# A change to a kernel

A Trainium2 kernel in raw Bass. Each change is traced through the code before it is run; then its result is given, and at the end why.

## The inputs

From the reference program:

~~~python
kernel_name = 'mk_xattn_ffn_d2_seqx_r4_46dfd6'
~~~

The reference program's inputs, by name, type and shape:

~~~text
x: float32 [2, 1024, 256]
ctx_768: float32 [2, 77, 192]
L0_xattn_Wq: float32 [256, 1024]
L0_xattn_Wk: float32 [192, 1024]
L0_xattn_Wv: float32 [192, 1024]
L0_xattn_Wo: float32 [1024, 256]
L0_xattn_bo: float32 [256]
L0_xattn_q_down: float32 [256, 32]
L0_xattn_q_up: float32 [32, 1024]
L0_xattn_q_alpha: float32 [1]
L0_xattn_k_down: float32 [192, 32]
L0_xattn_k_up: float32 [32, 1024]
L0_xattn_k_alpha: float32 [1]
L0_xattn_v_down: float32 [192, 32]
L0_xattn_v_up: float32 [32, 1024]
L0_xattn_v_alpha: float32 [1]
L0_xattn_o_down: float32 [1024, 32]
L0_xattn_o_up: float32 [32, 256]
L0_xattn_o_alpha: float32 [1]
L0_xattn_Wk_ipa: float32 [192, 1024]
L0_xattn_Wv_ipa: float32 [192, 1024]
L0_ffn_Wr1: float32 [256, 64]
L0_ffn_br1: float32 [64]
L0_ffn_Wr2: float32 [64, 8]
L0_ffn_br2: float32 [8]
L0_ffn_Ws1: float32 [256, 1024]
L0_ffn_bs1: float32 [1024]
L0_ffn_Ws2: float32 [1024, 256]
L0_ffn_bs2: float32 [256]
L0_ffn_We1: float32 [8, 256, 1024]
L0_ffn_be1: float32 [8, 1024]
L0_ffn_We2: float32 [8, 1024, 256]
L0_ffn_be2: float32 [8, 256]
L1_xattn_Wq: float32 [256, 256]
L1_xattn_bq: float32 [256]
L1_xattn_Wk: float32 [256, 192]
L1_xattn_bk: float32 [256]
L1_xattn_Wv: float32 [256, 192]
L1_xattn_bv: float32 [256]
L1_xattn_Wo: float32 [256, 256]
L1_xattn_bo: float32 [256]
L1_ffn_router_w: float32 [256, 8]
L1_ffn_w_in: float32 [8, 256, 256]
L1_ffn_b_in: float32 [8, 256]
L1_ffn_w_out: float32 [8, 256, 256]
L1_ffn_b_out: float32 [8, 256]
~~~

## The kernel

This version passes the check below. Parts that the changes do not touch are left out, as marked.

~~~python
import math
from contextlib import ExitStack
import concourse.bass as bass
from concourse import mybir
FP = mybir.dt.float32
FR = mybir.dt.float32r
I32 = mybir.dt.int32
ALU = mybir.AluOpType
ACT = mybir.ActivationFunctionType
AX = mybir.AxisListType
P = 128
NB, SEQ, D = 2, 1024, 256
# ... lines 13 to 84 left out
def wait(eng, sem, value):
    if not isinstance(value, int) or value > 0:
        eng.wait_ge(sem, value)
# ... lines 88 to 658 left out
def attention(nc, ctx, g, L, sem, after, deviation, opening, ahead=None):
# ... lines 660 to 1005 left out
    g.ident, g.before, g.ones = sb("ident", [P, P]), sb("before", [P, P]), sb("ones", [P, P])
# ... lines 1007 to 1060 left out
        self.ex, self.sh, self.pro, self.pro2, self.eq, self.tmp, self.far, self.both = (many() for _ in range(8))
        self.mx, self.sm, self.inv, self.p1, self.p2, self.i1, self.i2 = (each() for _ in range(7))
class Ahead:
    AGGREGATED = {7: (0, 4), 8: (4, 8), 10: (8, 10), 14: (10, 14)}
    EARLY = 4
    def __init__(self, nc, ctx, g, m, L, w, sem, retired):
        self.nc, self.g, self.m, self.w, self.sem, self.retired = nc, g, m, w, sem, retired
        T, RT = "ah_", Last.RT
# ... lines 1069 to 1086 left out
        self.s_xn_last = sem(T + "last_xn")
        self.s_w1d, self.s_w2d = ([sem(f"{T}{n}_loaded{q}") for q in range(2)] for n in ("w1", "w2"))
    def rows(self, t):
        if t < Last.RT:
            return self.m.xn[:, t, 0:D]
        return self.later_rows[:, t - Last.RT, :] if t < NT - 2 else self.last_rows[:, t - NT + 2, :]
    def results(self, ps_s, ps_x):
        RT = Last.RT
        four = [ps_s[:, q].rearrange("p (k t) -> p k t", k=DK) for q in range(2)]
        self.parts = ((four[0], 0, 4), (four[1], 4, 8), (four[0][:, :, 0:(RT - 8) * P], 8, RT))
        self.ps_l = ps_x[:, 0:RT * E].rearrange("p (t e) -> p t e", e=E)
    def sync(self, sp):
        sp.dma_start(self.router, self.w["r"]).then_inc(self.s_w, 16)
        for e in range(2):
            sp.dma_start(self.w1s[:, e, :], self.w["w1"][e]).then_inc(self.s_w1d[e], 16)
            sp.dma_start(self.w2s[:, e, :], self.w["w2"][e]).then_inc(self.s_w2d[e], 16)
    def transposes(self, pe, s_exp):
        pe.wait_ge(self.s_xn, Last.RT)
        for i, (to, t0, t1) in enumerate(self.parts):
            if i < 2:
                pe.wait_ge(s_exp, NT - 1 + i)
            else:
                pe.wait_ge(self.s_xf, 1)
            for k in range(DK):
                for t in range(t0, t1):
                    last = self.nc.tensor.transpose(to[:, k, (t - t0) * P:(t - t0 + 1) * P], self.rows(t)[:, k * P:(k + 1) * P],
                                                    self.g.ident[:])
            last.then_inc(self.s_t, 1)
    def logits(self, pe, part, s_xlo):
        if not part:
            pe.wait_ge(self.s_w, 16)
            pe.wait_ge(s_xlo, NT)
            pe.wait_ge(self.s_xf, 1)
        else:
            pe.wait_ge(self.s_xf, 3)
        for t in range(self.EARLY) if not part else range(self.EARLY, Last.RT):
            for k in range(DK):
                last = self.nc.tensor.matmul(self.ps_l[:, t, :], self.xf[:, k, t * P:(t + 1) * P], self.router[:, k, :],
                                             start=k == 0, stop=k == DK - 1)
        last.then_inc(self.s_lg, 1)
    def scalar(self, act):
        for i, (ps, t0, t1) in enumerate(self.parts):
            act.wait_ge(self.s_t, i + 1)
            self.nc.scalar.copy(self.xf[:, :, t0 * P:t1 * P], ps).then_inc(self.s_xf, 1)
    def normalise(self, eng, on, tiles, made):
        for t in tiles:
            on.tensor_scalar(self.rows(t), self.g.X[:, t, :], self.g.mv[:, t, 0:1], self.g.rstd[:, t:t + 1],
                             ALU.subtract, ALU.mult).then_inc(made, 1)
    def vector(self, dve):
        b, v = self.choice, self.nc.vector
        self.deviation.make(dve, 3)
        self.normalise(dve, v, range(NT - 2, NT), self.s_xn_last)
        dve.wait_ge(self.s_lg, 2)
        self.chain = Chain(self.nc, self.sem, "ah_")
        self.chain.link(dve, v.tensor_reduce(b.mx, self.ps_l, AX.X, ALU.max))
        self.chain.link(dve, v.tensor_tensor(b.sh, self.ps_l, b.mx.to_broadcast([P, b.n, E]), ALU.subtract))
        dve.wait_ge(self.s_xn_last, 2)
    def gpsimd(self, pool, probs, s_aggr):
        gp, d, made, xn = self.nc.gpsimd, self.deviation, self.s_dev, self.s_xn
        pool.wait_ge(s_aggr, 8)
        d.begin_on_gpsimd(pool, 0, made, 0)
        probs(10, 0)
        d.end_on_gpsimd(pool, 0, made, d.BEGIN)
        self.normalise(pool, gp, range(0, 3), xn)
        probs(11, 1)
        self.normalise(pool, gp, range(3, 7), xn)
        probs(12, 0)
        self.normalise(pool, gp, range(7, 8), xn)
        pool.wait_ge(s_aggr, 10)
        d.begin_on_gpsimd(pool, 1, made, d.LINKS)
        probs(13, 1)
        d.end_on_gpsimd(pool, 1, made, d.LINKS + d.BEGIN)
        self.normalise(pool, gp, range(8, Last.RT), xn)
        probs(14, 0)
        for h in self.retired:
            pool.sem_clear(h)
        probs(15, 1)
        pool.wait_ge(s_aggr, 14)
        d.on_gpsimd(pool, 2, made, 2 * d.LINKS)
        self.normalise(pool, gp, range(Last.RT, NT - 2), xn)
# ... lines 1167 to 1173 stand in the diff
    SINGLES = E - 1
    PAIRS = (UNITS - SINGLES) // 2
    TILES = PAIRS + SINGLES
    SLOTS = PAIRS * ST + (SINGLES + 1) * P
    SECOND = TOK + 2 * P
    def __init__(self, nc, ctx, g, m, L, w, sem, ahead):
        self.nc, self.g, self.L, self.w, self.sem, self.ahead = nc, g, L, w, sem, ahead
        T = self.T = "d_"
        sb = lambda name, shape, dt=FP: ctx.enter_context(nc.sbuf_tensor(T + name, shape, dt))
        self.W = DK * L.hid
        C = self.CT * P
        self.xn, self.yo = m.xn, m.yo
        self.xh, self.xl = sb("xh", [P, 2, DK, C], FR), sb("xl", [P, 2, DK, C], FR)
        self.w1h, self.w1l = sb("w1h", [P, E, self.W], FR), sb("w1l", [P, E, self.W], FR)
        self.b1s, self.b2d, self.wt = sb("b1s", [P, E, L.m1]), sb("b2d", [P, self.DT, D]), sb("wt", [P, self.DT, E])
        sb("kept", [P, (ahead.base - nc.sbuf_base) // 4 + 4 * self.W])
        self.w1s, self.w2s = ahead.w1s, ahead.w2s
        self.w2h, self.w2l = sb("w2h", [P, E, self.W], FR), sb("w2l", [P, E, self.W], FR)
        self.b1a, self.b2a = sb("b1_rows", [P, E, L.hid]), sb("b2_rows", [P, E, D])
        self.s_w1d, self.s_w2d = ahead.s_w1d, ahead.s_w2d
        self.s_w1h, self.s_w1l, self.s_w2h, self.s_w2l = (sem(T + n) for n in ("w1_high", "w1_low", "w2_high", "w2_low"))
        self.s_b1, self.s_b, self.s_id = sem(T + "first_biases_loaded"), sem(T + "biases_loaded"), sem(T + "row_numbers")
    def load(self, sp, e):
        q = e % 2
        wait(sp, self.s_w1l, e - 1)
        sp.dma_start(self.w1s[:, q, :], self.w["w1"][e]).then_inc(self.s_w1d[q], 16)
        wait(sp, self.s_w2l, e - 1)
        sp.dma_start(self.w2s[:, q, :], self.w["w2"][e]).then_inc(self.s_w2d[q], 16)
    def high_w1(self, act, e):
        act.wait_ge(self.s_w1d[e % 2], 16 * (e // 2 + 1))
        self.nc.scalar.copy(self.w1h[:, e, :], self.w1s[:, e % 2, :]).then_inc(self.s_w1h, 1)
    def high_w2(self, act, e):
        act.wait_ge(self.s_w2d[e % 2], 16 * (e // 2 + 1))
        self.nc.scalar.copy(self.w2h[:, e, :], self.w2s[:, e % 2, :]).then_inc(self.s_w2h, 1)
    def low_w1(self, dve, e):
        dve.wait_ge(self.s_w1h, e + 1)
        self.nc.vector.tensor_tensor(self.w1l[:, e, :], self.w1s[:, e % 2, :], self.w1h[:, e, :], ALU.subtract).then_inc(self.s_w1l, 1)
    def low_w2(self, dve, e):
        dve.wait_ge(self.s_w2h, e + 1)
        self.nc.vector.tensor_tensor(self.w2l[:, e, :], self.w2s[:, e % 2, :], self.w2h[:, e, :], ALU.subtract).then_inc(self.s_w2l, 1)
    def slots(self, pool, places, chosen):
        gp, c, RT = self.nc.gpsimd, self.numbering, self.RT
        PAIRS, SINGLES = self.PAIRS, self.SINGLES
        link = lambda ins: c.link(pool, ins)
        whole = float(3 << 22)
        (first, second, third), bounds, within = self.sums, self.bounds, self.within
        counts, twice, room, thr, up, down = first[:, :, E // 2:], self.twice, self.room, self.thr, self.up, self.down
        pairs, units = counts[:, 0, :], counts[:, 1, :]
        slot, pro, eq, tmp = self.slot, self.place, self.eq, self.tmp
        link(gp.tensor_scalar(units, places[:, RT, :], 1.0 / P, (P - 1) / (2.0 * P), ALU.mult, ALU.add))
        link(gp.tensor_scalar(units, units, whole, None, ALU.add))
        link(gp.tensor_scalar(units, units, -whole, None, ALU.add))
        link(gp.tensor_scalar(pairs, units, 0.5, -0.25, ALU.mult, ALU.add))
        link(gp.tensor_scalar(pairs, pairs, whole, None, ALU.add))
        link(gp.tensor_scalar(pairs, pairs, -whole, None, ALU.add))
        H = E // 2
        link(gp.tensor_tensor(second[:, :, H:], first[:, :, H:], first[:, :, H - 1:-1], ALU.add))
        link(gp.tensor_tensor(third[:, :, H:], second[:, :, H:], second[:, :, H - 2:-2], ALU.add))
        link(gp.tensor_tensor(bounds[:, 0], third[:, :, H:], third[:, :, H - 4:-4], ALU.add))
        link(gp.tensor_tensor(bounds[:, 1], bounds[:, 0], counts, ALU.subtract))
        link(gp.tensor_scalar(within[:], bounds[:, :, 0, :], float(PAIRS), None, ALU.min))
        gp.tensor_scalar(up[:], bounds[:, 1, 0:1, :], float(ST), None, ALU.mult).then_inc(self.s_up, 1)
        gp.tensor_tensor(room[:], within[:, 0:1, :], within[:, 1:2, :], ALU.subtract).then_inc(self.s_up, 1)
        link(gp.tensor_scalar(twice[:], within[:], -2.0, None, ALU.mult))
        pool.wait_ge(self.s_up, 2)
        gp.tensor_scalar(thr[:], room[:], float(ST), None, ALU.mult).then_inc(self.s_up, 1)
        link(gp.tensor_tensor(twice[:], twice[:], bounds[:, :, 1, :], ALU.add))
        link(gp.tensor_scalar(down[:], twice[:, 1:2, :], -float(P), float(PAIRS * ST + SINGLES * P - 1), ALU.mult, ALU.add))
        pool.wait_ge(self.s_up, 3)
        link(gp.tensor_tensor(down[:], down[:], thr[:], ALU.add))
        row = lambda a: a[:].to_broadcast([P, RT, E])
        at = places[:, 0:RT, :]
        gp.tensor_tensor(eq[:], at, row(thr), ALU.subtract).then_inc(self.s_up, 1)
        gp.tensor_tensor(tmp[:], at, row(up), ALU.add).then_inc(self.s_up, 1)
        link(gp.tensor_tensor(pro[:], row(down), at, ALU.subtract))
        pool.wait_ge(self.s_up, 5)
        gp.tensor_scalar(eq[:], eq[:], 0.0, None, ALU.is_lt).then_inc(self.s_up, 1)
        link(gp.tensor_tensor(tmp[:], tmp[:], pro[:], ALU.subtract))
        pool.wait_ge(self.s_up, 6)
        link(gp.tensor_tensor(tmp[:], tmp[:], eq[:], ALU.mult))
# ... lines 1254 to 1277 left out
    def run(self, out):
        nc, g, L, sem, T, CT, RT, DT = self.nc, self.g, self.L, self.sem, self.T, self.CT, self.RT, self.DT
        REST, FULL = self.REST, RT + self.REST
# ... lines 1281 to 1291 left out
        s_bias, s_bias_x = sem(T + "bias"), sem(T + "bias_added")
# ... lines 1293 to 1298 left out
        b_m1, b_h, b_hh, b_hl, b_m2, b_x = (sem(T + "rest_" + n) for n in ("first", "hidden", "hidden_high", "hidden_low", "second", "added"))
# ... lines 1300 to 1306 left out
        with ExitStack() as ctx:
# ... lines 1308 to 1342 left out
            rest = slice((CT - REST) * P, CT * P)
            bh, bl = (a[:, 1 - DQ, :, rest] for a in (self.xh, self.xl))
            xh, xl = self.xh[:, DQ], self.xl[:, DQ]
            parts = ((slice(RT + REST, RT + REST + 2), ps_d, xh[:, :, 0:2 * P], xl[:, :, 0:2 * P]),
                     (slice(RT, RT + REST), ps_r, bh, bl),
                     (slice(NT - 2, NT), ps_e, xh[:, :, 2 * P:], xl[:, :, 2 * P:]))
            AHEAD = self.AHEAD
            turn = lambda r: r % 2 if r < AHEAD else (TILES + r - AHEAD) % 2
            ps_bh = ps_x
            with nc.Block() as block:
                @block.sync
                def _(sp):
# ... lines 1355 to 1362 left out
                    for n in range(TILES):
# ... lines 1364 to 1372 left out
                        if n == 1:
                            sp.wait_ge(s_bias_x, 1)
# ... lines 1375 to 1382 left out
                    sp.wait_ge(b_x, REST * E)
# ... lines 1384 to 1390 left out
                def _(pe):
# ... lines 1392 to 1420 left out
                        if r == 1:
                            pe.wait_ge(s_sh, 1)
                            pe.wait_ge(s_both, 1)
                            nc.tensor.matmul(ps_c[:, 0:RT, :], g.before[:], c.both, start=True, stop=False)
                            nc.tensor.matmul(ps_c[:, RT, :], g.ones[:], c.both[:, 0, :], start=False, stop=False)
                            for t in range(RT):
                                to = RT - t - (t == 0)
                                last = nc.tensor.matmul(ps_c[:, t + 1:t + 1 + to, :], g.ones[:], c.both[:, t:t + 1, :].to_broadcast([P, to, E]),
                                                        start=False, stop=t == RT - 1)
                            last.then_inc(self.s_ct, 1)
                        if r == 2:
                            pe.wait_ge(self.s_cc, 1)
                        if r == E:
                            pe.wait_ge(s_wt, 1)
                            pe.wait_ge(s_h, M1 * (E - 1))
                            nc.tensor.transpose(ps_w, self.wt[:].rearrange("p t e -> p (t e)"), g.ident[:]).then_inc(s_wtt, 1)
                        if r >= 1:
                            pe.wait_ge(self.s_w2l, r)
                            pe.wait_ge(s_hl, M1 * r)
                            wait(pe, s_x, CT * (r - 2))
                            for a in range(CT):
                                ts = slice(a * P, (a + 1) * P)
                                for m in range(M1):
                                    ds = slice(m * D, (m + 1) * D)
                                    last = product(nc, ps_o[:, 1 - q, a, :], (hh[:, 1 - q, m, ts], hl[:, 1 - q, m, ts]),
                                                   (self.w2h[:, r - 1, ds], self.w2l[:, r - 1, ds]), m == 0, m == M1 - 1)
                                if a % 2 == 1:
                                    last.then_inc(s_m2, 1)
                    pe.wait_ge(s_wtt_sb, 1)
                    pe.wait_ge(self.s_b, 16 * 3)
                    pe.wait_ge(s_x, CT * (E - 1))
                    for a in range(0, DT, 2):
                        o = ps_b if a < REST else ps_o[:, 0, a - REST:a - REST + 2, :]
                        last = nc.tensor.matmul(o, wtt[:], b2d[0:DT * E, a:a + 2, :], start=True, stop=True)
                    last.then_inc(s_bias, 1)
                    weights = lambda a, e, cs: a[:, e, cs].rearrange("p o x -> p (o x)")
                    def first_of_rest(r):
                        q = turn(r)
                        if r == 0:
                            pe.wait_ge(s_wtt_sb, 1)
                        if r == 1:
                            pe.wait_ge(s_bias_x, 1)
                        if r < AHEAD:
                            pe.wait_ge(s_h, M1 * E)
                        else:
                            pe.wait_ge(r_xl, TILES)
                        wait(pe, b_h, r - 1)
                        for m in range(M1):
                            for k in range(DK):
                                ws = slice(k * hid + m * P, k * hid + (m + 1) * P)
                                last = product(nc, ps_bh[:, q, m, :], (self.w1h[:, r, ws], self.w1l[:, r, ws]),
                                               (bh[:, k, :], bl[:, k, :]), k == 0, k == DK - 1)
                        last.then_inc(b_m1, 1)
                    def second_of_rest(r):
                        q = turn(r)
                        pe.wait_ge(b_hl, r + 1)
                        if r < AHEAD:
                            pe.wait_ge(s_x, CT * E)
                        else:
                            pe.wait_ge(r_b2, TILES)
                        wait(pe, b_x, REST * (r - 1))
                        for a in range(REST):
                            ts = slice(a * P, (a + 1) * P)
                            for m in range(M1):
                                ds = slice(m * D, (m + 1) * D)
                                last = product(nc, ps_2[:, q, a, :], (rhh[:, q, m, ts], rhl[:, q, m, ts]),
                                               (self.w2h[:, r, ds], self.w2l[:, r, ds]), m == 0, m == M1 - 1)
                        last.then_inc(b_m2, 1)
                    for r in range(AHEAD + 1):
                        if r < AHEAD:
                            first_of_rest(r)
                        if r >= 1:
                            second_of_rest(r - 1)
                    pe.wait_ge(self.s_eid, 1)
                    expert_of = self.experts_of(mybir.EngineType.PE)
                    expert = [expert_of(0), expert_of(1)]
                    for i in range(-1, TILES + 2):
                        if i == TILES:
                            first_of_rest(AHEAD)
                        n = i + 1
# ... lines 1501 to 1507 stand in the diff
                                    last = nc.tensor.transpose(ps_x[:, n % 2, k, a * P:(a + 1) * P], xin[:, n % 2, a, k * P:(k + 1) * P], g.ident[:])
                            last.then_inc(r_tr, 1)
                        n = i
                        if 0 <= n < TILES:
                            e = expert[n]
                            pe.wait_ge(r_xl, n + 1)
                            wait(pe, r_b1, n - 1)
                            for a in range(rows_of(n)):
                                ts = slice(a * P, (a + 1) * P)
                                for k in range(DK):
                                    ws = slice(k * hid, (k + 1) * hid)
                                    last = product(nc, ps_1[:, n % 2, a, :], (rxh[:, n % 2, k, ts], rxl[:, n % 2, k, ts]),
                                                   (weights(self.w1h, e, ws), weights(self.w1l, e, ws)), k == 0, k == DK - 1)
                            last.then_inc(r_l1, 1)
                            if n + 2 < TILES:
                                expert.append(expert_of(n + 2))
                        n = i - 1
                        if 0 <= n < TILES:
                            if n == 0:
                                pe.wait_ge(s_x, CT * E)
                                pe.wait_ge(s_bias_x, 1)
                            pe.wait_ge(r_g, n + 1)
                            wait(pe, r_hl, n - 1)
                            for m in range(M1):
                                for a in range(rows_of(n)):
                                    last = nc.tensor.transpose(ps_t[:, n % 2, m, a * P:(a + 1) * P], hb[:, n % 2, a, m * P:(m + 1) * P], g.ident[:])
                            last.then_inc(r_t2, 1)
                        n = i - 2
                        if 0 <= n < TILES:
# ... lines 1537 to 1543 stand in the diff
                                for m in range(M1):
                                    ds = slice(m * D, (m + 1) * D)
                                    last = product(nc, ps_2[:, n % 2, a, :], (rhh[:, n % 2, m, ts], rhl[:, n % 2, m, ts]),
                                                   (weights(self.w2h, e, ds), weights(self.w2l, e, ds)), m == 0, m == M1 - 1)
                            last.then_inc(r_l2, 1)
                    for r in range(AHEAD + 1, E + 1):
                        if r < E:
                            first_of_rest(r)
                        second_of_rest(r - 1)
                @block.scalar
                def _(act):
                    a_ = nc.scalar
                    a_.copy(rh[:], ahead.router).then_inc(s_rh, 1)
                    self.high_w1(act, 0)
                    a_.activation(c.ex, c.sh, ACT.Exp).then_inc(c.s_ex, 1)
                    for i, (_, ps, h, _) in enumerate(parts):
                        act.wait_ge(s_t, i + 1)
                        a_.copy(h, ps).then_inc(s_xh, 1)
                    self.high_w1(act, 1)
                    self.high_w2(act, 0)
                    act.wait_ge(s_sh, 1)
                    a_.activation(b.ex[:], b.sh[:], ACT.Exp).then_inc(b.s_ex, 1)
                    a_.preload_act_table(L.func)
                    act.wait_ge(self.s_b1, 16)
                    for r in range(E):
                        q = r % 2
                        if 1 <= r and r + 1 < E:
                            self.high_w1(act, r + 1)
                        for m in range(M1):
                            act.wait_ge(s_m1, M1 * r + m + 1)
                            wait(act, s_hl, M1 * (r - 2) + m + 1)
                            a_.activation(hf[:, q, m, :], ps_h[:, q, m, :], L.func, bias=self.b1s[:, r, m:m + 1]).then_inc(s_h, 1)
                            act.wait_ge(s_h, M1 * r + m + 1)
                            wait(act, s_m2, 2 * (r - 1))
                            a_.copy(hh[:, q, m, :], hf[:, q, m, :]).then_inc(s_hh, 1)
                        if r + 1 < E:
                            self.high_w2(act, r + 1)
                        if r == 0:
                            act.wait_ge(self.s_ct, 1)
                            a_.copy(places[:], ps_c).then_inc(self.s_cc, 1)
                    act.wait_ge(s_wtt, 1)
                    a_.copy(wtt[:], ps_w).then_inc(s_wtt_sb, 1)
                    def hidden_of_rest(r):
                        q = turn(r)
                        act.wait_ge(b_m1, r + 1)
                        wait(act, b_hl, r - 1)
                        for m in range(M1):
                            last = a_.activation(hb[:, q, m, :], ps_bh[:, q, m, :], L.func, bias=self.b1s[:, r, m:m + 1])
                        last.then_inc(b_h, 1)
                        act.wait_ge(b_h, r + 1)
                        wait(act, b_m2, r - 1)
                        a_.copy(rhh[:, q], hb[:, q]).then_inc(b_hh, 1)
                    for r in range(AHEAD):
                        hidden_of_rest(r)
                    for i in range(-1, TILES + 2):
                        n = i + 1
                        if n < TILES:
                            t = P * rows_of(n)
                            act.wait_ge(r_tr, n + 1)
                            wait(act, r_l1, n - 1)
                            a_.copy(rxh[:, n % 2, :, 0:t], ps_x[:, n % 2, :, 0:t]).then_inc(r_xh, 1)
                        n = i - 1
                        if 0 <= n < TILES:
# ... lines 1607 to 1613 stand in the diff
                        if 0 <= n < TILES:
                            act.wait_ge(r_b1, n + 1)
                            h = hb[:, n % 2, 0:rows_of(n), :]
                            a_.activation(h, h, L.func).then_inc(r_g, 1)
                        n = i - 2
                        if 0 <= n < TILES:
                            act.wait_ge(r_b2, n + 1)
                            for a in range(rows_of(n)):
                                last = a_.activation(yo[:, n % 2, a, :], yo[:, n % 2, a, :], ACT.Copy, scale=gate[:, n, a:a + 1])
                            last.then_inc(r_ys, 1)
                    act.wait_ge(r_l2, TILES)
                    for r in range(AHEAD, E):
                        hidden_of_rest(r)
                @block.vector
                def _(dve):
                    v = nc.vector
                    dve.wait_ge(s_rh, 1)
                    v.tensor_tensor(rl[:], ahead.router, rh[:], ALU.subtract).then_inc(s_rl, 1)
                    self.low_w1(dve, 0)
                    for i, (_, ps, h, l) in enumerate(parts):
                        dve.wait_ge(s_xh, i + 1)
                        v.tensor_tensor(l, ps, h, ALU.subtract).then_inc(s_xl, 1)
                    dve.wait_ge(s_lg, 1)
                    self.chain.link(dve, v.tensor_reduce(b.mx[:], ps_l, AX.X, ALU.max))
                    v.tensor_tensor(b.sh[:], ps_l, b.mx[:].to_broadcast([P, DT, E]), ALU.subtract).then_inc(s_sh, 1)
                    top_two(nc, g, dve, self.chain, c)
                    v.tensor_tensor(c.both, c.is1, c.is2, ALU.add).then_inc(s_both, 1)
                    def choose_here():
                        top_two(nc, g, dve, self.chain, b)
                        self.chain.link(dve, v.tensor_tensor(b.both[:], b.is1[:], b.is2[:], ALU.add))
                        v.tensor_tensor(wt[:], b.pro[:], b.both[:], ALU.mult).then_inc(s_wt, 1)
                        dve.wait_ge(s_wt, 1)
                    x = g.X[:, FULL:NT, :]
                    for r in range(E + 1):
                        q = r % 2
                        if r + 1 < E:
                            self.low_w1(dve, r + 1)
                        if r < E:
                            wait(dve, s_m2, 2 * (r - 1))
                            for m in range(M1):
                                dve.wait_ge(s_hh, M1 * r + m + 1)
                                v.tensor_tensor(hl[:, q, m, :], hf[:, q, m, :], hh[:, q, m, :], ALU.subtract).then_inc(s_hl, 1)
                        if r == 0:
                            self.low_w2(dve, 0)
                        if r == 1:
                            choose_here()
                        if r == E - 2:
                            self.tiles(dve)
                        if r + 1 < E:
                            self.low_w2(dve, r + 1)
                        if r >= 1:
                            wait(dve, s_x, CT * (r - 1))
                            for a in range(CT):
                                t = FULL + a
                                if a % 2 == 0:
                                    dve.wait_ge(s_m2, 2 * (r - 1) + a // 2 + 1)
                                v.scalar_tensor_tensor(out=g.X[:, t, :], in0=ps_o[:, 1 - q, a, :], scalar=wt[:, t - RT, r - 1:r],
                                                       in1=g.X[:, t, :], op0=ALU.mult, op1=ALU.add).then_inc(s_x, 1)
                    dve.wait_ge(s_bias, 1)
                    dve.wait_ge(s_x, CT * E)
                    v.tensor_tensor(x, x, ps_o[:, 0], ALU.add)
                    v.tensor_tensor(g.X[:, RT:FULL, :], g.X[:, RT:FULL, :], ps_b, ALU.add).then_inc(s_bias_x, 1)
                    dve.wait_ge(s_bias_x, 1)
                    def low_of_rest(r):
                        q = turn(r)
                        dve.wait_ge(b_hh, r + 1)
                        wait(dve, b_m2, r - 1)
                        v.tensor_tensor(rhl[:, q], hb[:, q], rhh[:, q], ALU.subtract).then_inc(b_hl, 1)
                    def add_rest(r):
                        q = turn(r)
                        dve.wait_ge(b_m2, r + 1)
                        wait(dve, b_x, REST * r)
                        for a in range(REST):
                            t = RT + a
                            v.scalar_tensor_tensor(out=g.X[:, t, :], in0=ps_2[:, q, a, :], scalar=wt[:, t - RT, r:r + 1],
                                                   in1=g.X[:, t, :], op0=ALU.mult, op1=ALU.add).then_inc(b_x, 1)
                    for r in range(AHEAD + 1):
                        if r < AHEAD:
                            low_of_rest(r)
                        if r >= 1:
# ... lines 1694 to 1736 left out
                    for r in range(AHEAD, E + 1):
                        if r < E:
                            low_of_rest(r)
                        if r > AHEAD:
# ... lines 1741 to 1790 left out
        self.is1, self.is2, self.both, self.slot = (t8(n) for n in ("is1", "is2", "both", "slot"))
# ... lines 1792 to 2025 left out
    S = L.sh_tiles
# ... lines 2027 to 2398 left out
        def attend(own, L, prepare, before, early, after, deviation, ahead=None):
# ... lines 2400 to 2503 left out
~~~

## The check

Each version is built for the chip and then run in the instruction-level simulator with its race detector on. The run must end, and the outputs must be finite and agree with the reference within bounds. A version can fail by a data race, a semaphore race, a deadlock, NaN or inf, wrong values, a read of memory that it has not written, or a refusal by the build. The simulator fills memory that was never written with NaN and refuses most reads of bytes that still belong to an earlier tile.

## Change 1, to the kernel above

~~~diff
--- before.py
+++ after.py
@@ -1167,7 +1167,7 @@
         pool.wait_ge(xn, NT - 2)
 class Last:
     CT = 4
-    REST, AHEAD = 2, 3
+    REST, AHEAD = 2, 0
     DT = CT + REST
     RT = NT - DT
     UNITS = (RT * P * TOPK + E * (P - 1)) // P
@@ -1501,7 +1501,9 @@
                         if n < TILES:
                             pe.wait_ge(s_in[n % 2], 16 * (n // 2 + 1))
                             if n == 0:
-                                pe.wait_ge(b_h, AHEAD)
+                                wait(pe, b_h, AHEAD)
+                            if n == 1:
+                                pe.wait_ge(s_bias_x, 1)
                             wait(pe, r_xl, n - 1)
                             for k in range(DK):
                                 for a in range(rows_of(n)):
@@ -1537,7 +1539,7 @@
                             e = expert[n]
                             pe.wait_ge(r_hl, n + 1)
                             if n == 0:
-                                pe.wait_ge(b_x, REST * AHEAD)
+                                wait(pe, b_x, REST * AHEAD)
                             wait(pe, r_b2, n - 1)
                             for a in range(rows_of(n)):
                                 ts = slice(a * P, (a + 1) * P)
@@ -1607,7 +1609,7 @@
                             t = P * rows_of(n)
                             act.wait_ge(r_t2, n + 1)
                             if n == 0:
-                                act.wait_ge(b_m2, AHEAD)
+                                wait(act, b_m2, AHEAD)
                             wait(act, r_l2, n - 1)
                             a_.copy(rhh[:, n % 2, :, 0:t], ps_t[:, n % 2, :, 0:t]).then_inc(r_hh, 1)
                         n = i
~~~

### Trace

1. Hunks in order.
- `REST, AHEAD = 2, 0`: changes `turn`, the loop bounds on PE, Activation and Vector, and the waits on `b_h`, `b_x`, `b_m2`.
- PE tile loop: `wait(pe, b_h, AHEAD)` at n = 0, and a new `pe.wait_ge(s_bias_x, 1)` at n = 1, ahead of transposes into `ps_x`.
- PE second layer: `wait(pe, b_x, REST * AHEAD)` before `ps_2`.
- Activation: `wait(act, b_m2, AHEAD)` before `rhh`.

2. Wait values. `wait` issues only for `value > 0`, so the three guarded waits vanish. What they protected was the rest experts 0 to 2 using `ps_bh`, `ps_2` and `rhh` before the tiles. `range(AHEAD + 1)` is now r = 0 alone, with `r < 0` and `r >= 1` both false, and Activation's `range(0)` is empty. No such earlier users remain.

3. Are all E rest experts still done? PE calls `first_of_rest(0)` at i == TILES, then for r = 1 to E it calls `first_of_rest(r)` if r < E and `second_of_rest(r - 1)`. Activation runs `hidden_of_rest` for 0 to E-1. Vector's last printed loop is `range(AHEAD, E + 1)`, with `low_of_rest(r)` for r < E and an `r > AHEAD` branch whose body is left out. Experts 0 to E-1 each appear once in the printed first, second, hidden and low calls. The final `sp.wait_ge(b_x, REST * E)` needs 2E.

4. Tile 0 now writes `ps_x[:, 0]` much earlier on PE's queue, with no rest expert before it, and `ps_bh = ps_x`. Which waits did `first_of_rest(0)` make before writing that slot? They were `s_wtt_sb` >= 1 and `s_h` >= M1*E. PE already waits `s_wtt_sb` before the bias matmuls. At r = E it waits `s_hl` >= M1*E. Each `s_hl` follows Vector's wait on `s_hh`, and Activation's `hh` copy follows its own wait on `s_h`. So every `ps_h` read by Activation has finished. The old first use of slot 0 did not wait on `s_bias_x` either, so slot 0 needs nothing more than was needed before.

5. Slot 1: the old `first_of_rest(1)` waited on `s_bias_x`, which implies that Vector finished reading `ps_b`. Now tile 1, at i = 0, writes `ps_x[:, 1]`. The added `n == 1` wait stands directly before those transposes. It also precedes the first `ps_1` write, which is tile 0 in the same i = 0 trip.

6. Can that wait deadlock? `s_bias_x` needs `s_bias` and `s_x` >= CT*E. PE issued both `s_bias` and the last `s_m2` before the tile loop, and Vector's chain to `s_bias_x` does not depend on tiles. It closes.

7. `ps_t` and `ps_2`: at tile 0 of `ps_t`, PE waits `s_x` >= CT*E and `s_bias_x`. `ps_2` for tile 0 comes a trip later (i = 2 against i = 1). The `s_x` wait that `second_of_rest` made for r < AHEAD is therefore already held on the same queue.

8. Moved SBUF writes. Activation writes `rxh[:, 0]` after `r_tr` >= 1, and this no longer implies `s_bias_x`. Could it overlap something still in use? PE's bias matmuls precede the transposes, and the Trainium skill's TensorE page says matmuls complete in program order, so their operands are finished. Vector's remaining reads are `wt`, `g.X` and PSUM; `wt` and the rest rows of X must survive for `add_rest`, and the rows from FULL on receive results there. The allocation of `rxh` and `hb` is left out, but the printed orders expose no conflict. `hb[:, 0]` is used after `r_l1`, later still.

9. Return to the rest after tiles. `turn(0)` is TILES % 2 and `turn(1)` is the other slot. PE waits `r_xl` >= TILES before `ps_bh`, and `r_b2` >= TILES before `ps_2`. Activation waits `r_l2` >= TILES before `hb` and `rhh`, so PE has read all tile hiddens. Vector writes `rhl` after `b_hh` >= 1, which follows that. For r = 0 and 1, `wait(act, b_hl, r - 1)` and `wait(act, b_m2, r - 1)` are empty, and those two slots have only tile users, already covered.

10. Middle trip r = 2: `first_of_rest(2)` waits `b_h` >= 1, so the slot of r = 0 has been read. `second_of_rest(2)` waits `b_x` >= 2, which is both additions of expert 0. Last trip r = E: only `second_of_rest(E-1)`, with `b_hl` >= E. PE runs `first_of_rest(1)` before `second_of_rest(0)`, and its `b_h` wait is 0, so there is no cycle.

11. `bh`, `bl`, `w1h` and `w2h` for experts 0 to 2 are now read after the tiles. Experts 3 and up already read the same `bh`, `bl` then, and tiles can choose any expert's weights, so all stay live. Accumulation into `g.X` still follows `s_bias_x`. Lines 1694 to 1736, Vector's tile loop, are left out.

12. Weighing: no printed access loses its order. The riskiest is tile 1's transposes into `ps_x[:, 1]`, closed by the new `pe.wait_ge(s_bias_x, 1)`. A hidden alias of `rxh` is the residual doubt. The forecast is a pass.

Verdict before the run: it passes the check (chance of passing: 85 in 100).

### Result

The version passed the check. It also gave the right result on a Trainium2 chip.

## Why change 1 passed

A near version failed with a data race:

~~~text
PsumBankConflict: PSUM bank conflict (core 0): PE WRITE(d_ps_h) and the earlier DVE READ(d_ps_h) both use PSUM bank 1, partitions 0-31, and nothing orders them: the earlier instruction is DVE instruction #1133 and engine PE is only synchronized with DVE instructions through #1127.
Prior Instruction I-11462 : DVE TensorTensor out=[dt.float32@X_set+2560:[[4096, 128], [1, 512]]] in=[dt.float32@X_set+2560:[[4096, 128], [1, 512]], dt.float32@d_ps_h_set+512:[[2048, 128], [1, 512]]] op=AluOpType.add  update:S[d_bias_added]++1
[cut]
~~~

From that version to this one:

~~~diff
--- before.py
+++ after.py
@@ -1502,5 +1502,7 @@
                             pe.wait_ge(s_in[n % 2], 16 * (n // 2 + 1))
                             if n == 0:
-                                pe.wait_ge(b_h, AHEAD)
+                                wait(pe, b_h, AHEAD)
+                            if n == 1:
+                                pe.wait_ge(s_bias_x, 1)
                             wait(pe, r_xl, n - 1)
                             for k in range(DK):
@@ -1538,5 +1540,5 @@
                             pe.wait_ge(r_hl, n + 1)
                             if n == 0:
-                                pe.wait_ge(b_x, REST * AHEAD)
+                                wait(pe, b_x, REST * AHEAD)
                             wait(pe, r_b2, n - 1)
                             for a in range(rows_of(n)):
@@ -1608,5 +1610,5 @@
                             act.wait_ge(r_t2, n + 1)
                             if n == 0:
-                                act.wait_ge(b_m2, AHEAD)
+                                wait(act, b_m2, AHEAD)
                             wait(act, r_l2, n - 1)
                             a_.copy(rhh[:, n % 2, :, 0:t], ps_t[:, n % 2, :, 0:t]).then_inc(r_hh, 1)
~~~

With `AHEAD` at 0, no `first_of_rest(1)` runs before the tiles. In the passing kernel that call carried `pe.wait_ge(s_bias_x, 1)` ahead of the first `ps_bh[:, 1]` write, and `ps_bh = ps_x`. Vector's last bias add still reads `ps_b`. The new `if n == 1:` wait takes over that duty: it stands before tile 1's transposes into `ps_x[:, 1]`, and in the same trip before the first `ps_1` write.

The near version lacks it. Its message names a DVE add from `d_ps_h_set+512` into `X_set+2560`, with an increment of `d_bias_added`. At 256 columns a tile, 2560 is tile 10, which is `RT`, so this is the `g.X[:, RT:FULL, :]` add of `ps_b`, in bank 1. PE was synchronized with DVE only through #1127, while the read is #1133. The PE instruction is not named; tile 1's transpose is likely. PE's own waits on `s_bias_x` left in the near version, at tile 0 of `ps_t` and in `first_of_rest(1)`, come later.

The other changed lines only drop waits on 0. The rule is from the message and from the Trainium skill's PSUM page: two engines touching one bank and quadrant must be ordered.

The trace in hindsight. The forecast was right. Step 5 decided it: it named the wait lost with `first_of_rest(1)`, the `ps_b` read it protected, and the added line that restores it. Step 4 rightly freed slot 0, and step 6 rightly excluded a cycle. Steps 4, 5 and 7 rested on the left-out PSUM layout; the near version's message confirms that `ps_b` fills bank 1 of `d_ps_h`. Step 8 left open an alias of `rxh`, and step 11 Vector's unprinted tile loop; the simulator pass settles both for the checker. The chip run shows a right result only.

To carry over. When a count that moves work ahead of a loop is set to zero, list the waits made inside the skipped calls and check that the new first writer of each shared PSUM bank still waits for the bank's last reader on the other engine.
